# Final layer norm moved from the vector engine to the scalar engine with a wider output ring, and the sort's running count re-based by one

A Trainium2 kernel in raw Bass, reviewed for correctness before it was run.

## The reference

~~~python
import numpy as np
import jax
import jax.numpy as jnp
def _softmax(x, axis=-1):
    return jax.nn.softmax(x, axis=axis)
def _gelu(x):
    return jax.nn.gelu(x, approximate=True)
def _silu(x):
    return jax.nn.silu(x)
def _sigmoid(x):
    return jax.nn.sigmoid(x)
def _layernorm(x, axis=-1, eps=1e-05):
    m = jnp.mean(x, axis=axis, keepdims=True)
    v = jnp.var(x, axis=axis, keepdims=True)
    return (x - m) / jnp.sqrt(v + eps)
def _scatter_add(tgt, idx, src, axis=0):
    return tgt.at[idx].add(src)
def _segment_sum(src, seg, n):
    return jax.ops.segment_sum(src, seg, n)
kernel_name = 'mk_gnn_resnorm_d2_gnn_r8_ed14ac'
def setup_inputs(seed: int=0):
    np.random.seed(seed)
    _w = jnp.asarray
    def _rec_inputs():
        import jax
        import jax.numpy as jnp
        _gk = jax.random.key(seed)
        x = -0.0003713 + 1 * jax.random.normal(jax.random.fold_in(_gk, 1), (6250, 256), jnp.float32)
        _s = jax.random.randint(jax.random.fold_in(_gk, 2), (50000,), 0, 6250, jnp.int32)
        _d = jax.random.randint(jax.random.fold_in(_gk, 3), (50000,), 0, 6250, jnp.int32)
        _loop = jnp.arange(6250, dtype=jnp.int32)
        src = jnp.concatenate([_s, _d, _loop])
        dst = jnp.concatenate([_d, _s, _loop])
        _o = jnp.argsort(dst, stable=True)
        src = src[_o]
        dst = dst[_o]
        edge_type_8 = jax.random.randint(jax.random.fold_in(_gk, 12), (106250,), 0, 8, jnp.int32)
        return (x, src, dst, edge_type_8)
    x, src, dst, edge_type_8 = _rec_inputs()
    def _L0_gnn_setup():
        import jax, jax.numpy as jnp
        import numpy as np
        N_NODES = 6250
        N_EDGES = 100000
        D_IN = 256
        D_OUT = 256
        key = jax.random.key(seed)
        k1, k2, k3, k4 = jax.random.split(key, 4)
        bound = 1.0 / np.sqrt(D_IN)
        vertex_features = jax.random.normal(k1, (N_NODES, D_IN), dtype=jnp.float32)
        edge_index = jax.random.randint(k2, (2, N_EDGES), 0, N_NODES, dtype=jnp.int32)
        w0 = jax.random.uniform(k3, (D_IN, D_OUT), minval=-bound, maxval=bound, dtype=jnp.float32)
        w1 = jax.random.uniform(k4, (D_IN, D_OUT), minval=-bound, maxval=bound, dtype=jnp.float32)
        return {'vertex_features': vertex_features, 'edge_index': edge_index, 'w0': w0, 'w1': w1}
    _L0_gnn_all = _L0_gnn_setup()
    _L0_gnn_in = {k: v for k, v in _L0_gnn_all.items() if k in ('w0', 'w1')}
    del _L0_gnn_all
    def _L1_gnn_setup():
        import jax, jax.numpy as jnp
        import numpy as np
        N, E, R, H, D = (3750, 37500, 8, 8, 32)
        IN_F = 256
        NEG_SLOPE = 0.2
        key = jax.random.key(seed)
        k = jax.random.split(key, 6)
        x = jax.random.normal(k[0], (N, IN_F), dtype=jnp.float32)
        W = jax.random.normal(k[1], (R, H * D, IN_F), dtype=jnp.float32) * 0.05
        attn_src = jax.random.normal(k[2], (H, D), dtype=jnp.float32) * 0.1
        attn_dst = jax.random.normal(k[3], (H, D), dtype=jnp.float32) * 0.1
        edge_index = jax.random.randint(k[4], (2, E), 0, N, dtype=jnp.int64) if jax.config.read('jax_enable_x64') else jax.random.randint(k[4], (2, E), 0, N, dtype=jnp.int32)
        edge_type = jax.random.randint(k[5], (E,), 0, R, dtype=edge_index.dtype)
        return dict(x=x, W=W, attn_src=attn_src, attn_dst=attn_dst, edge_index=edge_index, edge_type=edge_type)
    _L1_gnn_all = _L1_gnn_setup()
    _L1_gnn_in = {k: v for k, v in _L1_gnn_all.items() if k in ('W', 'attn_src', 'attn_dst')}
    del _L1_gnn_all
    return {'x': x, 'src': src, 'dst': dst, 'edge_type_8': edge_type_8, 'L0_gnn_w0': _L0_gnn_in['w0'], 'L0_gnn_w1': _L0_gnn_in['w1'], 'L1_gnn_W': _L1_gnn_in['W'], 'L1_gnn_attn_src': _L1_gnn_in['attn_src'], 'L1_gnn_attn_dst': _L1_gnn_in['attn_dst']}
def reference(x, src, dst, edge_type_8, L0_gnn_w0, L0_gnn_w1, L1_gnn_W, L1_gnn_attn_src, L1_gnn_attn_dst):
    import jax
    import jax.numpy as jnp
    def _L0_gnn_ref(vertex_features, edge_index, w0, w1):
        import jax, jax.numpy as jnp
        import numpy as np
        N_NODES = 6250
        N_EDGES = 100000
        D_IN = 256
        D_OUT = 256
        w0_features = vertex_features @ w0
        w1_features = vertex_features @ w1
        dst, src = (edge_index[0], edge_index[1])
        messages = w1_features[src]
        neighbours = jax.ops.segment_sum(messages, dst, num_segments=vertex_features.shape[0])
        return jax.nn.relu(w0_features + neighbours)
    def _L1_gnn_ref(x, W, attn_src, attn_dst, edge_index, edge_type):
        import jax, jax.numpy as jnp
        import numpy as np
        N, E, R, H, D = (3750, 37500, 8, 8, 32)
        IN_F = 256
        NEG_SLOPE = 0.2
        n = x.shape[0]
        r = W.shape[0]
        h, d = attn_src.shape
        h_all = jnp.einsum('nf,rof->rno', x, W).reshape(r, n, h, d)
        src, dst = (edge_index[0], edge_index[1])
        h_src = h_all[edge_type, src]
        h_dst = h_all[edge_type, dst]
        scores = jnp.einsum('ehd,hd->eh', h_src, attn_src) + jnp.einsum('ehd,hd->eh', h_dst, attn_dst)
        scores = jnp.where(scores > 0, scores, NEG_SLOPE * scores)
        amax = jnp.maximum(jax.ops.segment_max(scores, dst, num_segments=n), 0.0)
        w = jnp.exp(scores - amax[dst])
        denom = jax.ops.segment_sum(w, dst, num_segments=n) + 1e-12
        w = w / denom[dst]
        msg = h_src * w[..., None]
        out = jax.ops.segment_sum(msg, dst, num_segments=n)
        return out.reshape(n, h * d)
    edge_index = jnp.stack([src, dst])
    x = _layernorm(x + _L0_gnn_ref(x, edge_index, L0_gnn_w0, L0_gnn_w1), axis=-1)
    x = _layernorm(x + _L1_gnn_ref(x, L1_gnn_W, L1_gnn_attn_src, L1_gnn_attn_dst, edge_index, edge_type_8), axis=-1)
    return x
_drawn_inputs = setup_inputs
def setup_inputs(seed=0):
    import zlib
    import numpy as np
    out = dict(_drawn_inputs(seed))
    spreads = {}
    factors = {}
    for name, (base, spread) in spreads.items():
        noise = np.random.default_rng([zlib.crc32(name.encode()), seed]).standard_normal(out[name].shape)
        drawn = base * np.exp(spread * noise) if base else spread * noise
        out[name] = jnp.asarray(drawn.astype(out[name].dtype))
    for name, factor in factors.items():
        out[name] = (out[name] * factor).astype(out[name].dtype)
    return out
~~~

## The kernel before

This version passed the check below.

Parts that the change does not touch are left out, as marked.

~~~python
from contextlib import ExitStack
import concourse.bass as bass
from concourse import mybir
P = 128
F32 = mybir.dt.float32
BF16 = mybir.dt.bfloat16
I32 = mybir.dt.int32
ALU = mybir.AluOpType
ACT = mybir.ActivationFunctionType
X = mybir.AxisListType.X
BIG = 1.0e30
NO_NODE = 8191.0
LN_EPS = 1e-5
DEN_EPS = 1e-12
SLOPE = 0.2
def graph_layers(nc, x, xT, src, dst, etype, w0, w1, W, WT, attn_src, attn_dst, out):
    N, D = x.shape
    E = src.shape[0]
    R = W.shape[0]
    H, HD = attn_src.shape
    DC = D // P
    NT = -(-N // P) + 1
    NT += NT % 2
    NP_ = NT * P
    ET = -(-E // P)
    TAIL = E - (ET - 1) * P
    B = P // H
    NB = -(-(ET + NT - 2) // B)
    STEPS = B * NB
    BLK = -(-STEPS // P)
    KP = BLK * P
    FULL = (ET - 1) // P
    REST = (ET - 1) - FULL * P
    RH = R * H
    AW = D + H
    KW = 2 * P + 2
    SLOTS = B + 1
    assert D == H * HD and B * H == P
    BK = NT // 2
    SPAN = 2 * P
    KR = BLK * P
    FULLR = E // KR
    PP = 4
    TB = PP * BLK
    NBT = -(-(-(-E // KR)) // PP)
    HC = P // 2
    WW = (TB * P + BK * (2 * HC - 2)) // HC
    COLS = -(-((E + BK * (P - 1)) // P) // 8) * 8
    NG = COLS // 4
    RING = 8
    OH = COLS // 2
    MASKED = 13
    assert WW <= P and COLS <= KR and OH <= 512 and E <= P * KR and NP_ * 512 < 2 ** 24
    def dram(name, shape, dt):
        return nc.dram_tensor(name, shape, dt, kind="Internal").ap()
# ... lines 56 to 66 left out
    with ExitStack() as ctx:
        def sb(name, shape, dt):
            return ctx.enter_context(nc.sbuf_tensor(name, shape, dt))
        def sem(name):
            return ctx.enter_context(nc.semaphore(name))
        nodes = sb("nodes", [P, NT * AW], F32)
        RW = 25600
        region = sb("region", [P, RW], F32)
        ZW = 4864 + NT * RH
# ... lines 76 to 91 left out
        ps = ctx.enter_context(nc.psum_tensor("ps", [P, 8, 512], F32))
# ... lines 93 to 102 left out
        GA = 13312
# ... lines 104 to 229 left out
        links = [view(edge_z, o + 2 * H * SLOTS * h, 2, H * SLOTS) for h in range(2)]; o += 4 * H * SLOTS
        fore = view(edge_z, o, H, SLOTS); o += H * SLOTS
        back = view(edge_z, o, H * SLOTS + 1); o += H * SLOTS + 1
        picked = [view(edge_z, o + H * SLOTS * n, H * SLOTS) for n in range(2)]; o += 2 * H * SLOTS
        hm = view(edge_z, o, 1); o += 1
        inits = view(edge_z, o, 2); o += 2
        top = view(edge_z, o, H); o += H
        drop = view(edge_z, o, H); o += H
        factor = view(edge_z, o, H); o += H
        fm = view(edge_z, o, H); o += H
        x1_back = [view(edge_z, o + 2 * D * h, 2, D) for h in range(2)]; o += 4 * D
        assert o <= 4864
        o = 0
        den = view(region, o, 2, 2, H); o += 4 * H
        res = [view(region, o + 2 * D * h, 2, D) for h in range(2)]; o += 4 * D
        fin = [view(region, o + D * h, D) for h in range(2)]; o += 2 * D
        names = """pads_set edges_in acol_in w_in iotas setup sort_ps sort_in y_ps y_done y_kept bt_made masked counted v_made
            wd_made cells_made scans places summed wp_made at_made at_filled win_v win_a moved halves_made s_near s_made
            o_ps y_ready segs0 sel0_near sel0_made added0 pool_turns rows_stored firsts_made step_rows steps_stored
            tables_ps tables_out local_out lasts_io feat_kept firsts_io kl_kept links_io links_made wT_in relu_made
            stats_made stats_seen aggr_made veps_made rstd_made xn_made xt_ps xts_made ab_ps ab_copied h_made h_copied
            begun mask_made st_ps st_made b_made prod_made bsel_made z_made zl_made turned sloped run_made
            hm_made lev_ps lev_in swept picked_made fore_made drop_made carry_kept peaked shifted factors fm_made fm_ps
            scaled exps w_turned w_ready aparts sel_made acc_zero msgs segs added den_made rden_made res_made sum_made
            fin_made""".split()
        (pads_set, edges_in, acol_in, w_in, iotas, setup, sort_ps, sort_in, y_ps, y_done, y_kept, bt_made, masked,
         counted, v_made, wd_made, cells_made, scans, places, summed, wp_made, at_made, at_filled, win_v, win_a, moved,
         halves_made, s_near, s_made, o_ps, y_ready, segs0, sel0_near, sel0_made, added0, pool_turns, rows_stored,
         firsts_made, step_rows, steps_stored, tables_ps, tables_out, local_out, lasts_io, feat_kept, firsts_io,
         kl_kept, links_io, links_made, wT_in, relu_made, stats_made, stats_seen, aggr_made, veps_made, rstd_made,
         xn_made, xt_ps, xts_made, ab_ps, ab_copied, h_made, h_copied, begun, mask_made, st_ps, st_made,
         b_made, prod_made, bsel_made, z_made, zl_made, turned, sloped, run_made, hm_made, lev_ps, lev_in, swept,
         picked_made, fore_made, drop_made, carry_kept, peaked, shifted, factors, fm_made, fm_ps, scaled, exps,
         w_turned, w_ready, aparts, sel_made, acc_zero, msgs, segs, added, den_made, rden_made, res_made, sum_made,
         fin_made) = [sem(n) for n in names]
        xt_in = [sem(f"xt_in{h}") for h in range(2)]
        y_stored = [sem(f"y_stored{h}") for h in range(2)]
# ... lines 267 to 270 left out
        x1_in = [sem(f"x1_in{h}") for h in range(2)]
        stored = [sem(f"stored{h}") for h in range(2)]
        h_stored = [sem(f"h_stored{h}") for h in range(2)]
        gath = [[sem(f"gath{s}{q}") for q in range(4)] for s in range(4)]
        block = ctx.enter_context(nc.Block())
        ds = bass.ds
        ITN = NT // 2
        assert NT % 2 == 0
        SU = {}
        PS = {"wab": 1, "counts": 2, "v": 3, "wide": 3, "q": 8, "bucket": 9}
        IN = {"wab": 1, "v": 3, "wide": 7, "q": 9, "w_f": 10, "bucket": 12, "cells": 12}
        def in_pairs(eng, first, end, body):
            with eng.Fori(0, (end - first) // 2) as i:
                for n in range(first, first + 2):
# ... lines 285 to 301 left out
        AT = {"pads": 2, "rows": 12, "firsts": 16, "tiles": 20, "gather": 34, "local": 46, "turn": 50, "edges": 68,
              "square": 76, "borders": 92, "whole": 108, "links": 124}
        @block.vector
        def _(v):
            n = [0]
            def do(ins):
                n[0] += 1
                ins.then_inc(setup, 1)
                v.wait_ge(setup, n[0])
            v.memset(src_i, NT * P).then_inc(pads_set, 1)
            v.memset(dst_i, 0).then_inc(pads_set, 1)
            v.memset(minus_half[:, :], -0.5).then_inc(pads_set, 1)
# ... lines 314 to 350 left out
            do(v.scalar_tensor_tensor(out=v_row, in0=dst_i, scalar=512.0, in1=loc_i, op0=ALU.mult, op1=ALU.add))
            do(v.tensor_scalar(count[0], bt, float(BK), None, ALU.is_lt))
            v.scalar_tensor_tensor(out=v_row, in0=v_row, scalar=1.0, in1=count[0], op0=ALU.add,
                                   op1=ALU.mult).then_inc(v_made, 1)
            v.wait_ge(v_made, 1)
            v.wait_ge(sort_ps, PS["counts"])
            before_p, first_p, past_p, total_p = [ps[:, 7, BK * k:BK * (k + 1)] for k in range(4)]
            each = ones[:, 0:1].to_broadcast([P, BK])
            do(v.tensor_scalar(cols_i, total_p, float(P - 1), None, ALU.add))
            do(v.tensor_scalar(cols_i, cols_i, 7, None, ALU.logical_shift_right))
            do(v.tensor_copy(cols_f, cols_i))
            do(v.tensor_tensor_scan(cols_to, each, cols_f, 0.0, ALU.mult, ALU.add))
            do(v.tensor_tensor(col_at, cols_to, cols_f, ALU.subtract))
            do(v.tensor_scalar(col_128, col_at, float(P), None, ALU.mult))
            do(v.tensor_tensor(ends_i[:, 0, :], first_p, col_128, ALU.add))
            do(v.scalar_tensor_tensor(out=ends_i[:, 1, :], in0=past_p, scalar=float(HC - 1), in1=col_128,
                                      op0=ALU.add, op1=ALU.add))
            do(v.tensor_scalar(ends_i, ends_i, 6, None, ALU.logical_shift_right))
            do(v.tensor_copy(ends_f, ends_i))
            do(v.tensor_tensor(new_f, ends_f[:, 1, :], ends_f[:, 0, :], ALU.subtract))
            do(v.tensor_tensor_scan(wins_to, each, new_f, 0.0, ALU.mult, ALU.add))
            do(v.tensor_tensor(wd[:, 0, :], wins_to, new_f, ALU.subtract))
            do(v.tensor_tensor(base, ends_f[:, 0, :], wd[:, 0, :], ALU.subtract))
            do(v.tensor_copy(wd[:, 1, :], base))
            do(v.tensor_tensor(wd[:, 1, 1:BK], base[:, 1:BK], base[:, 0:BK - 1], ALU.subtract))
            do(v.scalar_tensor_tensor(out=start, in0=base, scalar=float(-HC), in1=before_p, op0=ALU.mult, op1=ALU.add))
            do(v.scalar_tensor_tensor(out=start, in0=start, scalar=-1.0, in1=col_128, op0=ALU.add, op1=ALU.add))
            SU["wd"] = n[0]
            v.wait_ge(masked, MASKED)
            v.wait_ge(counted, BK - MASKED)
            def put(t):
                v.wait_ge(scans, t + 1)
                if t >= 3:
                    v.wait_ge(summed, t - 2)
                v.scalar_tensor_tensor(out=place[t % 3], in0=bt, scalar=float(t), in1=count[t % 2],
                                       op0=ALU.is_equal, op1=ALU.mult).then_inc(places, 1)
            for t in range(BK):
                if t >= 2:
                    v.wait_ge(places, t - 1)
                v.tensor_tensor_scan(count[t % 2], ones[:, 0:1].to_broadcast([P, KR]), masks[t], start[:, t:t + 1],
                                     ALU.mult, ALU.add).then_inc(scans, 1)
                if t >= 1:
                    put(t - 1)
            put(BK - 1)
            v.wait_ge(sort_in, IN["wide"])
            do(v.scalar_tensor_tensor(out=jumps, in0=wide[:, :, 0:BK], scalar=part[:, 0:1], in1=wide[:, :, BK:2 * BK],
                                      op0=ALU.is_le, op1=ALU.mult))
            do(v.tensor_reduce(goes_f, jumps, X, ALU.add))
            do(v.tensor_scalar(goes_i, goes_f, part[:, 0:1], None, ALU.add))
            do(v.tensor_scalar(col_i, goes_i, 1, None, ALU.logical_shift_right))
            do(v.tensor_scalar(odd_i, goes_i, 1, None, ALU.bitwise_and))
            do(v.tensor_copy(goes_col, col_i))
            SU["goes"] = n[0]
            do(v.tensor_copy(sides[:, 1, :], odd_i))
            do(v.tensor_scalar(sides[:, 0, :], sides[:, 1, :], -1.0, 1.0, ALU.mult, ALU.add))
            v.wait_ge(sort_in, IN["q"])
# ... lines 407 to 410 left out
            def places_of(k):
                if k >= 3:
                    v.wait_ge(moved, k - 2)
                tiles = slice(TB * k, TB * k + TB)
                v.tensor_tensor(at[k % 3], iota_row[:, 0:HC].unsqueeze(1).to_broadcast([P, TB, HC]),
                                p_i[:, tiles].unsqueeze(2).to_broadcast([P, TB, HC]), ALU.is_equal).then_inc(at_made, 1)
            def windows_of(k):
                if k >= 4:
# ... lines 419 to 422 left out
            def halves_of(k):
# ... lines 424 to 426 left out
                v.tensor_tensor(halves[k % 2][0:WW, :, :], ps[0:WW, 2 + k % 2, 0:HC].unsqueeze(1).to_broadcast([WW, 2, HC]),
                                sides[0:WW, :, k].unsqueeze(2).to_broadcast([WW, 2, HC]), ALU.mult).then_inc(halves_made, 1)
            for k in range(NBT):
                places_of(k)
# ... lines 431 to 545 left out
            def link_rows():
                NBX = KP // B
# ... lines 548 to 550 left out
                v.tensor_copy(links_x[0:NBX, 0, :, 1:SLOTS],
                              links_c[0:NBX, 0, :].unsqueeze(1).to_broadcast([NBX, H, B])).then_inc(links_made, 1)
                v.tensor_copy(links_x[0:NBX, 1, :, 0:B],
                              links_c[0:NBX, 1, :].unsqueeze(1).to_broadcast([NBX, H, B])).then_inc(links_made, 1)
            bucket_regs = [v.alloc_register(f"bucket{k}") for k in range(16)]
            v.wait_ge(sort_in, IN["bucket"])
            v.wait_ge(y_done, NT)
            def add_columns(g, bucket):
                for u in range(4):
# ... lines 560 to 596 left out
            for h in range(2):
                v.sem_inc(x1_kept[h], 16)
            def normalise(it, par, turns):
                v.wait_ge(rstd_made, it + 1)
                v.wait_ge(xt_ps, it + 1)
                v.wait_ge(x1_kept[par], 16 * (turns + 1))
                for h in range(2):
                    v.tensor_scalar(xn[par][:, h, :], tmp[par][:, h, :], moments[par][:, h, 0:1],
                                    rstd[par][:, h:h + 1], ALU.subtract, ALU.mult).then_inc(xn_made, 1)
            def node_sums(it, par, turns):
                x1 = tmp[par]
                v.wait_ge(xt_in[par], 16 * (turns + 1 + (ITN + 1 - par) // 2))
                v.wait_ge(xn_made, 2 * it + 2)
                v.scalar_tensor_tensor(out=x1, in0=sums0[:, ds(2 * it * D, 2 * D)].rearrange("p (t n) -> p t n", t=2),
                                       scalar=0.0, in1=x_two[par], op0=ALU.max, op1=ALU.add).then_inc(relu_made, 1)
                if not (isinstance(it, int) and it == 0):
                    normalise(it - 1, 1 - par, turns - 1 if par == 0 else turns)
# ... lines 614 to 616 left out
                for h in range(2):
                    v.wait_ge(stats_made, 2 * it + h + 1)
                    v.sem_inc(stats_seen, 1)
                    v.bn_aggr(moments[par][:, h, :], stats[h][:, :]).then_inc(aggr_made, 1)
                v.wait_ge(aggr_made, 2 * it + 2)
                v.tensor_scalar(veps[par][:, :], moments[par][:, :, 1], LN_EPS, None, ALU.add).then_inc(veps_made, 1)
            node_sums(0, 0, 0)
            in_pairs(v, 1, ITN, node_sums)
# ... lines 625 to 641 left out
            def mask(b):
                v.tensor_tensor(tmask[b % 2], type_t[:, ds(B * b, B)].unsqueeze(2).to_broadcast([P, B, R]),
                                iota8[:, :].unsqueeze(1).to_broadcast([P, B, R]), ALU.is_equal).then_inc(mask_made, 1)
            def select(b, q):
                g = 4 * b + q
# ... lines 647 to 689 left out
            def batch(i):
# ... lines 691 to 701 left out
                if c:
                    v.wait_ge(z_made, i + 1)
                    v.scalar_tensor_tensor(out=z_c[h], in0=z_c[h], scalar=SLOPE, in1=z_c[h],
                                           op0=ALU.mult, op1=ALU.max).then_inc(zl_made, 1)
                if o:
                    weigh(i - 2, 3)
# ... lines 708 to 719 left out
                if c:
                    v.wait_ge(sloped, i + 1)
                    v.wait_ge(kl_in[h], 16 * (i // 2 + 1))
                    v.tensor_tensor_scan(run, kl[h][:, 0:P], s_row[h], 0.0, ALU.mult, ALU.max).then_inc(run_made, 1)
                if o:
                    add_sum(i - 2, 3, 0, halves_at[i - 2, 1][4])
                if c:
                    v.tensor_tensor_reduce(out=led, in0=kl[h][:, P + 2:KW], in1=s_row[h], scale=1.0, scalar=0.0,
                                           op0=ALU.mult, op1=ALU.max, accum_out=hm).then_inc(hm_made, 1)
                if a:
                    weigh(i - 1, 0)
# ... lines 731 to 740 left out
                if c:
# ... lines 742 to 744 left out
                    v.tensor_tensor_scan(fore.rearrange("p h k -> p (h k)"), links_at[:, 0, :], lev_A, 0.0,
                                         ALU.mult, ALU.max).then_inc(swept, 1)
                if a:
                    rescale(i - 1, halves_at[i - 1, 0][0])
                if c:
                    v.tensor_tensor_scan(back[:, 0:H * SLOTS][:, ::-1], links_at[:, 1, :][:, ::-1], lev_H[:, ::-1], 0.0,
                                         ALU.mult, ALU.max).then_inc(swept, 1)
                if a:
                    add_sum(i - 1, 0, 0, halves_at[i - 1, 0][0])
# ... lines 754 to 772 left out
                if c:
                    pick_end(1)
                    v.tensor_tensor(top, carry, back[:, 0:H * SLOTS].rearrange("p (h k) -> p h k", h=H)[:, :, 0],
                                    ALU.max).then_inc(drop_made, 1)
                if c:
                    v.wait_ge(picked_made, 2 * i + 2)
                    v.tensor_tensor_scan(peak, kl[h][:, 0:P], s_row[h], inits[:, 0:1], ALU.mult,
                                         ALU.max).then_inc(fore_made, 1)
                if a:
                    add_sum(i - 1, 1, 0, halves_at[i - 1, 0][4])
                if c:
                    v.wait_ge(drop_made, 2 * i + 1)
                    v.tensor_tensor(drop, carry, top, ALU.subtract).then_inc(drop_made, 1)
                    v.wait_ge(fore_made, i + 1)
                    v.tensor_tensor_scan(peak[:, ::-1], kl[h][:, 1:P + 1][:, ::-1], peak[:, ::-1], inits[:, 1:2],
                                         ALU.mult, ALU.max).then_inc(peaked, 1)
                if a:
                    add_sum(i - 1, 1, 1, halves_at[i - 1, 0][5])
                if c:
                    v.wait_ge(peaked, i + 3)
                    v.tensor_tensor(s_row[h], s_row[h], peak, ALU.subtract).then_inc(shifted, 1)
                if a:
                    weigh(i - 1, 2)
                    add_sum(i - 1, 1, 2, halves_at[i - 1, 0][6])
                if p:
                    select(i + 1, 3)
                if c:
                    v.wait_ge(drop_made, 2 * i + 2)
                    v.tensor_copy(carry, fore[:, :, B]).then_inc(carry_kept, 1)
                if p:
                    selected(i + 1, 3)
                if a:
                    add_sum(i - 1, 1, 3, halves_at[i - 1, 0][7])
                if is_batch(i + 2):
                    mask(i + 2)
                if c:
                    v.wait_ge(factors, i + 1)
                    v.tensor_scalar(fm, factor, 1.0, ident[:, 0:1], ALU.subtract, ALU.mult).then_inc(fm_made, 1)
            in_batches(batch)
            v.wait_ge(added, STEPS + 4)
            for h in range(2):
                v.sem_inc(stored[h], 16)
            v.sem_inc(fin_made, 4)
            def finish(it, par):
                v.wait_ge(rstd_made, ITN + it + 1)
                for h in range(2):
                    v.wait_ge(stored[h], 16 * (it + 1))
                    v.tensor_scalar(fin[h], res[par][:, h, :], moments[par][:, h, 0:1], rstd[par][:, h:h + 1],
                                    ALU.subtract, ALU.mult).then_inc(fin_made, 1)
            def residual_sums(it, par, turns):
                x2 = res[par]
                two = acc[:, ds(2 * it * AW, 2 * AW)].rearrange("p (t n) -> p t n", t=2)
                v.tensor_scalar(den[:, 0, :, :], two[:, :, D:AW], DEN_EPS, None, ALU.add).then_inc(den_made, 1)
                v.wait_ge(den_made, it + 1)
                v.reciprocal(den[:, 1, :, :], den[:, 0, :, :]).then_inc(rden_made, 1)
                v.wait_ge(rden_made, it + 1)
                v.wait_ge(fin_made, 2 * it + 2)
                v.tensor_tensor(x2.rearrange("p t (h d) -> p t h d", h=H),
                                two[:, :, 0:D].rearrange("p t (h d) -> p t h d", h=H),
                                den[:, 1, :, :].unsqueeze(3).to_broadcast([P, 2, H, HD]), ALU.mult).then_inc(res_made, 1)
                if not (isinstance(it, int) and it == 0):
                    finish(it - 1, 1 - par)
                v.wait_ge(res_made, it + 1)
                v.wait_ge(x1_in[par], 16 * (turns + 1))
                v.tensor_tensor(x2, x2, x1_back[par], ALU.add).then_inc(sum_made, 1)
                v.wait_ge(sum_made, it + 3)
                for h in range(2):
                    v.bn_stats(stats[h][:, :], x2[:, h, :]).then_inc(stats_made, 1)
                for h in range(2):
                    v.wait_ge(stats_made, 2 * (ITN + it) + h + 1)
                    v.sem_inc(stats_seen, 1)
                    v.bn_aggr(moments[par][:, h, :], stats[h][:, :]).then_inc(aggr_made, 1)
                v.wait_ge(aggr_made, 2 * (ITN + it) + 2)
                v.tensor_scalar(veps[par][:, :], moments[par][:, :, 1], LN_EPS, None, ALU.add).then_inc(veps_made, 1)
            residual_sums(0, 0, 0)
            in_pairs(v, 1, ITN, residual_sums)
            finish(ITN - 1, (ITN - 1) % 2)
        @block.sync
        def _(sp):
            sp.wait_ge(pads_set, 2)
            for a, arr in ((src_i, src), (dst_i, dst)):
                sp.dma_start(a[0:FULLR, :], arr[0:FULLR * KR].rearrange("(p e) -> p e", e=KR)).then_inc(edges_in, 16)
                sp.dma_start(a[FULLR:FULLR + 1, 0:E - FULLR * KR],
                             arr[FULLR * KR:E].rearrange("(p e) -> p e", p=1)).then_inc(edges_in, 16)
            for a, att in enumerate((attn_src, attn_dst)):
                sp.dma_start(acol[:, a, :], att.rearrange("h d -> (h d)").rearrange("(c p) -> p c", p=P),
                             allow_slow_non_contiguous=True).then_inc(acol_in, 16)
            sp.dma_start(w_nat, W.rearrange("r (c p) f -> p r c f", p=P)).then_inc(w_in, 16)
            for a, w in enumerate((w1, w0)):
                sp.dma_start(w01[:, :, a * D:(a + 1) * D], w.rearrange("(c p) n -> p c n", p=P)).then_inc(w_in, 16)
            def load_chunk(it):
                if it >= 2:
# ... lines 865 to 934 left out
            def keep_nodes(it):
                par = it % 2
                sp.wait_ge(xn_made, 2 * it + 6)
                sp.dma_start(x1_d[2 * it * P:2 * it * P + 2 * P, :].rearrange("(t p) n -> p t n", p=P),
                             xn[par]).then_inc(x1_kept[par], 16)
            assert (2 * ITN - 1) * P > N - P and N <= (2 * ITN - 1) * P
            load_nodes(0)
            load_nodes(1)
# ... lines 943 to 945 left out
            keep_nodes(ITN - 2)
            keep_nodes(ITN - 1)
            sp.wait_ge(begun, 1)
            def load_steps(b, par):
                sp.wait_ge(st_ps, 4 * b + 4)
                sp.dma_start(feat[par][0:3, :], feat_d[:, ds(B * P * b, B * P)]).then_inc(feat_in[par], 16)
                sp.wait_ge(peaked, b + 1)
                sp.dma_start(kl[par], kl_d[ds(P * b, P), :]).then_inc(kl_in[par], 16)
                sp.dma_start(links[par].rearrange("p a n -> p (a n)"),
                             level_d[ds(b, 1), :].rearrange("a n -> (a n)").partition_broadcast(P)).then_inc(links_in[par], 16)
            in_pairs(sp, 0, NB, lambda b, par, turns: load_steps(b, par))
            def load_x1(it, par):
                sp.wait_ge(sum_made, it + 1)
                sp.dma_start(x1_back[par], x1_d[ds(2 * it * P, 2 * P), :]
                             .rearrange("(t p) n -> p t n", p=P)).then_inc(x1_in[par], 16)
            def store_out(it):
                for h in range(2):
                    sp.wait_ge(fin_made, 2 * it + h + 5)
                    sp.dma_start(out[ds((2 * it + h) * P, P), :], fin[h]).then_inc(stored[h], 16)
            load_x1(0, 0)
            load_x1(1, 1)
            def last_pair(it, par, turns):
                load_x1(it, par)
                store_out(it - 2)
            in_pairs(sp, 2, ITN, last_pair)
            store_out(ITN - 2)
            sp.wait_ge(fin_made, NT - 2 + 5)
            sp.dma_start(out[(NT - 2) * P:N, :], fin[0][0:N - (NT - 2) * P, :]).then_inc(stored[0], 16)
            sp.wait_ge(stored[0], 16 * ((NT - 2) // 2 + 2))
            sp.wait_ge(stored[1], 16 * ((NT - 2) // 2 + 1))
        @block.gpsimd
        def _(g):
            g.iota(it_i, [[1, KR]], base=0, channel_multiplier=0).then_inc(iotas, 1)
            g.iota(pt_i, [[0, 1]], base=0, channel_multiplier=1).then_inc(iotas, 1)
            g.wait_ge(places, 1)
            g.tensor_copy(q_row, place[0]).then_inc(summed, 1)
            for t in range(1, BK):
                g.wait_ge(places, t + 1)
                g.wait_ge(summed, t)
                g.tensor_tensor(q_row, q_row, place[t % 3], ALU.add).then_inc(summed, 1)
            g.wait_ge(sort_in, IN["v"])
            for k in range(NBT):
                g.wait_ge(at_made, k + 1)
                g.tensor_tensor(at[k % 3], at[k % 3], v_col[:, TB * k:TB * k + TB].unsqueeze(2).to_broadcast([P, TB, HC]),
                                ALU.mult).then_inc(at_filled, 1)
            node_bound = g.snap(g.to_reg(NP_ - 1))
            row_bound = g.snap(g.to_reg(NP_ * R - 1))
            def gather_columns(c):
                if c >= RING:
                    g.wait_ge(segs0, 4 * (c - RING) + 4)
                g.sem_inc(pool_turns, 1)
                for u in range(4):
                    k = 4 * c + u
# ... lines 999 to 1017 left out
            def inverse_deviation(it, par):
                g.wait_ge(veps_made, it + 1)
                g.tensor_tensor(rstd[par][:, :], veps[par][:, :], minus_half[:, :], ALU.pow).then_inc(rstd_made, 1)
            in_pairs(g, 0, ITN, lambda it, par, turns: inverse_deviation(it, par))
            for h in range(2):
                g.wait_ge(h_stored[h], 16 * (ITN + 1))
            ha_rows = ha_d.rearrange("n (r w) -> (n r) w", w=AW)
            def gather(b, s):
                for q in range(4):
                    g.wait_ge(segs, B * b + 4 * q + 4)
                    g.sem_inc(pool_turns, 1)
                    for u in range(4):
                        k = 4 * q + u
                        g.indirect_dma_start(rows[s][:, k, :], None, ha_rows,
                                             bass.IndirectOffsetOnAxis(ap=idx_t[:, B * b + k:B * b + k + 1], axis=0),
                                             bounds_check=row_bound, oob_is_err=True).then_inc(gath[s][q], 16)
            g.wait_ge(begun, 1)
            for b in range(NB):
                gather(b, b % 4)
            def finish(it, par, turns):
                g.wait_ge(veps_made, ITN + it + 1)
                g.tensor_tensor(rstd[par][:, :], veps[par][:, :], minus_half[:, :], ALU.pow).then_inc(rstd_made, 1)
            in_pairs(g, 0, ITN, finish)
        @block.scalar
        def _(a):
            a.wait_ge(setup, SU["iotas"])
            a.wait_ge(bt_made, 1)
            for t in range(MASKED, BK):
                k = t - MASKED
                if k >= 2:
                    a.wait_ge(counted, k - 1)
                a.activation(place[1 + k % 2], bt, ACT.Abs, bias=iota_row[:, t:t + 1], scale=-1.0).then_inc(s_near, 1)
                a.wait_ge(s_near, k + 1)
                a.activation(masks[t], place[1 + k % 2], ACT.Relu, bias=ones[:, 0:1], scale=-1.0,
                             accum_out=cnt[:, t:t + 1]).then_inc(counted, 1)
            a.wait_ge(sort_ps, PS["wab"])
            wps = ps[:, 6, 0:DC * 2 * RH].rearrange("p (c r a h) -> p c r a h", c=DC, r=R, a=2)
            for c in range(DC):
# ... lines 1056 to 1084 left out
            def windows_of(k):
# ... lines 1086 to 1091 left out
                last.then_inc(s_near, 1)
                a.wait_ge(s_near, BK - MASKED + k // 4 + 1 + max(k - 2, 0))
                a.activation(to, to, ACT.Relu, bias=ones[:, 0:1], scale=-1.0).then_inc(win_a, 1)
            def columns_of(k):
                if k >= 2:
                    a.wait_ge(o_ps, k - 1)
                a.activation(S_c[k % 2], iota_c, ACT.Abs, bias=goes_col[:, k:k + 1], scale=-1.0).then_inc(s_near, 1)
                a.wait_ge(s_near, BK - MASKED + k + 1 + (k + 6) // 4)
                a.activation(S_c[k % 2], S_c[k % 2], ACT.Relu, bias=ones[:, 0:1], scale=-1.0).then_inc(s_made, 1)
            a.wait_ge(setup, SU["goes"])
            windows_of(0)
# ... lines 1103 to 1114 left out
            def column_one_hots(c):
# ... lines 1116 to 1122 left out
                a.activation(sel0[c % 4].rearrange("p u n -> p (u n)"), sel0[c % 4].rearrange("p u n -> p (u n)"), ACT.Relu,
                             bias=ones[:, 0:1], scale=-1.0).then_inc(sel0_made, 1)
            def turned_tables(b):
                a.wait_ge(tables_ps, b + 1)
# ... lines 1127 to 1141 left out
            def copy_tables(it):
                for h in range(2):
# ... lines 1144 to 1154 left out
                    a.wait_ge(ab_copied, tile + 2)
                    a.dma_start(ha_d[ds(tile * P, P), :], h_out[h].rearrange("p r w -> p (r w)")).then_inc(h_stored[h], 16)
            def node_pair(it, par, turns):
                copy_nodes(it - 1, 1 - par)
                copy_tables(it - 2)
# ... lines 1160 to 1176 left out
            def one_hots(b, q):
                a.wait_ge(aparts, 4 * b + q + 1)
                a.wait_ge(segs, B * b + 4 * q + 52)
                a.activation(sel[q].rearrange("p u e -> p (u e)"), apart[q % 2].rearrange("p u e -> p (u e)"), ACT.Relu,
                             bias=ones[:, 0:1], scale=-1.0).then_inc(sel_made, 1)
            def batch(i):
                h = i % 2
# ... lines 1184 to 1206 left out
                if summing:
                    one_hots(i - 1, 2)
                    distances(i - 1, 3)
                if is_batch(i + 2):
                    node_rows(i + 2, 0)
                if summing:
                    one_hots(i - 1, 3)
                if c:
                    a.wait_ge(drop_made, 2 * i + 2)
                    a.activation(factor, drop, ACT.Exp).then_inc(factors, 1)
                    a.wait_ge(shifted, i + 1)
                    a.activation(e_row, s_row[h], ACT.Exp).then_inc(exps, 1)
                    a.wait_ge(w_turned, i + 1)
                    a.copy(rows[i % 4][:, :, D:AW], ps[:, 7, 0:P].rearrange("p (k h) -> p k h", k=B)).then_inc(w_ready, 1)
            in_batches(batch)
        @block.tensor
        def _(t):
            t.wait_ge(setup, SU["blk"])
            t.wait_ge(w_in, 48)
            for fc in range(DC):
                for r in range(R):
                    for c in range(DC):
                        mm = t.matmul(ps[:, 6, fc * 2 * RH + r * 2 * H:fc * 2 * RH + (r + 1) * 2 * H],
                                      lhsT=w_nat[:, r, c, fc * P:(fc + 1) * P], rhs=blk[:, c, :],
                                      start=(c == 0), stop=(c == DC - 1))
            mm.then_inc(sort_ps, 1)
            t.wait_ge(masked, MASKED)
            t.wait_ge(counted, BK - MASKED)
            for n, lhsT in enumerate((earlier, batch_first, batch_past, ones[:, 0:1].to_broadcast([P, P]))):
                mm = t.matmul(ps[:, 7, BK * n:BK * n + BK], lhsT=lhsT, rhs=cnt, start=True, stop=True)
            mm.then_inc(sort_ps, 1)
# ... lines 1238 to 1245 left out
            for n in range(4):
                for k in range(8 * n, 8 * n + 8):
                    mm = t.matmul(ps[:, 4 + n, 2 * BK * (k - 8 * n):2 * BK * (k - 8 * n) + 2 * BK],
                                  lhsT=ident[:, PP * k:PP * k + 1].to_broadcast([P, P]),
                                  rhs=wd.rearrange("p a n -> p (a n)"), start=True, stop=True)
                mm.then_inc(sort_ps, 1)
            for tile in range(NT):
# ... lines 1253 to 1260 left out
                mm.then_inc(y_ps, 1)
            t.wait_ge(summed, BK)
            t.wait_ge(sort_in, IN["wide"])
            turn_rows(q_row, 6).then_inc(sort_ps, 1)
            def move(k):
                t.wait_ge(at_filled, k + 1)
# ... lines 1267 to 1282 left out
            for k in range(NBT):
                move(k)
                if k == 1:
                    t.wait_ge(setup, SU["bucket"])
                    t.wait_ge(y_done, NT)
                    for b in range(BLK):
                        mm = t.matmul(ps[0:1, b // 4, (b % 4) * P:(b % 4) * P + P], lhsT=b_f[:, b:b + 1], rhs=ident[:, :],
# ... lines 1290 to 1339 left out
            def tables(it, par):
                t.wait_ge(xts_made, it + 2)
                for h in range(2):
# ... lines 1343 to 1353 left out
                    mm.then_inc(ab_ps, 1)
            def node_pair(it, par, turns):
                turn_nodes(it - 1, 1 - par)
                tables(it - 2, par)
# ... lines 1358 to 1361 left out
            tables(ITN - 1, (ITN - 1) % 2)
            t.wait_ge(h_copied, 4 * NT + 4)
            t.wait_ge(ab_copied, NT + 1)
            t.wait_ge(begun, 1)
            t.sem_inc(st_ps, 8)
# ... lines 1367 to 1444 left out
def kernel(x, src, dst, edge_type_8, L0_gnn_w0, L0_gnn_w1, L1_gnn_W, L1_gnn_attn_src, L1_gnn_attn_dst):
# ... lines 1446 to 1459 left out
    aps = {k: nc.dram_tensor(k + "_in", a.shape, mybir.dt.from_np(a.dtype), kind="ExternalInput").ap()
           for k, a in arrays.items()}
    out = nc.dram_tensor("out", (n, d), F32, kind="ExternalOutput").ap()
# ... lines 1463 to 1466 left out
~~~

## The change

The last normalisation leaves VectorE. GpSimd forms `rstd`, `minus_mean` and `shift`, ScalarE computes `Identity(x * rstd + shift)`, and VectorE goes straight on to the next pair of tiles. `fin` grows from two to four tiles so that a pair can be normalised while the preceding pair is still being stored, which also removes the semaphore presets. In the sort, the per-bucket scan becomes an add and max over `masks[t]` alone, and the minus one moves out of `start` into GpSimd's first write of `q_row`.

~~~diff
--- before.py
+++ after.py
@@ -241,9 +241,11 @@
         assert o <= 4864
         o = 0
         den = view(region, o, 2, 2, H); o += 4 * H
         res = [view(region, o + 2 * D * h, 2, D) for h in range(2)]; o += 4 * D
-        fin = [view(region, o + D * h, D) for h in range(2)]; o += 2 * D
+        fin = [view(region, o + D * h, D) for h in range(4)]; o += 4 * D
+        minus_mean = [view(region, o + 2 * h, 2) for h in range(2)]; o += 4
+        shift = [view(region, o + 2 * h, 2) for h in range(2)]; o += 4
         names = """pads_set edges_in acol_in w_in iotas setup sort_ps sort_in y_ps y_done y_kept bt_made masked counted v_made
             wd_made cells_made scans places summed wp_made at_made at_filled win_v win_a moved halves_made s_near s_made
             o_ps y_ready segs0 sel0_near sel0_made added0 pool_turns rows_stored firsts_made step_rows steps_stored
             tables_ps tables_out local_out lasts_io feat_kept firsts_io kl_kept links_io links_made wT_in relu_made
@@ -373,9 +375,9 @@
             do(v.tensor_tensor(base, ends_f[:, 0, :], wd[:, 0, :], ALU.subtract))
             do(v.tensor_copy(wd[:, 1, :], base))
             do(v.tensor_tensor(wd[:, 1, 1:BK], base[:, 1:BK], base[:, 0:BK - 1], ALU.subtract))
             do(v.scalar_tensor_tensor(out=start, in0=base, scalar=float(-HC), in1=before_p, op0=ALU.mult, op1=ALU.add))
-            do(v.scalar_tensor_tensor(out=start, in0=start, scalar=-1.0, in1=col_128, op0=ALU.add, op1=ALU.add))
+            do(v.tensor_tensor(start, start, col_128, ALU.add))
             SU["wd"] = n[0]
             v.wait_ge(masked, MASKED)
             v.wait_ge(counted, BK - MASKED)
             def put(t):
@@ -386,10 +388,10 @@
                                        op0=ALU.is_equal, op1=ALU.mult).then_inc(places, 1)
             for t in range(BK):
                 if t >= 2:
                     v.wait_ge(places, t - 1)
-                v.tensor_tensor_scan(count[t % 2], ones[:, 0:1].to_broadcast([P, KR]), masks[t], start[:, t:t + 1],
-                                     ALU.mult, ALU.add).then_inc(scans, 1)
+                v.tensor_tensor_scan(count[t % 2], masks[t], masks[t], start[:, t:t + 1],
+                                     ALU.add, ALU.max).then_inc(scans, 1)
                 if t >= 1:
                     put(t - 1)
             put(BK - 1)
             v.wait_ge(sort_in, IN["wide"])
@@ -809,30 +811,20 @@
                     v.wait_ge(factors, i + 1)
                     v.tensor_scalar(fm, factor, 1.0, ident[:, 0:1], ALU.subtract, ALU.mult).then_inc(fm_made, 1)
             in_batches(batch)
             v.wait_ge(added, STEPS + 4)
-            for h in range(2):
-                v.sem_inc(stored[h], 16)
-            v.sem_inc(fin_made, 4)
-            def finish(it, par):
-                v.wait_ge(rstd_made, ITN + it + 1)
-                for h in range(2):
-                    v.wait_ge(stored[h], 16 * (it + 1))
-                    v.tensor_scalar(fin[h], res[par][:, h, :], moments[par][:, h, 0:1], rstd[par][:, h:h + 1],
-                                    ALU.subtract, ALU.mult).then_inc(fin_made, 1)
             def residual_sums(it, par, turns):
                 x2 = res[par]
                 two = acc[:, ds(2 * it * AW, 2 * AW)].rearrange("p (t n) -> p t n", t=2)
                 v.tensor_scalar(den[:, 0, :, :], two[:, :, D:AW], DEN_EPS, None, ALU.add).then_inc(den_made, 1)
                 v.wait_ge(den_made, it + 1)
                 v.reciprocal(den[:, 1, :, :], den[:, 0, :, :]).then_inc(rden_made, 1)
                 v.wait_ge(rden_made, it + 1)
-                v.wait_ge(fin_made, 2 * it + 2)
+                if not isinstance(it, int) or it >= 2:
+                    v.wait_ge(fin_made, 2 * it - 2)
                 v.tensor_tensor(x2.rearrange("p t (h d) -> p t h d", h=H),
                                 two[:, :, 0:D].rearrange("p t (h d) -> p t h d", h=H),
                                 den[:, 1, :, :].unsqueeze(3).to_broadcast([P, 2, H, HD]), ALU.mult).then_inc(res_made, 1)
-                if not (isinstance(it, int) and it == 0):
-                    finish(it - 1, 1 - par)
                 v.wait_ge(res_made, it + 1)
                 v.wait_ge(x1_in[par], 16 * (turns + 1))
                 v.tensor_tensor(x2, x2, x1_back[par], ALU.add).then_inc(sum_made, 1)
                 v.wait_ge(sum_made, it + 3)
@@ -844,10 +836,10 @@
                     v.bn_aggr(moments[par][:, h, :], stats[h][:, :]).then_inc(aggr_made, 1)
                 v.wait_ge(aggr_made, 2 * (ITN + it) + 2)
                 v.tensor_scalar(veps[par][:, :], moments[par][:, :, 1], LN_EPS, None, ALU.add).then_inc(veps_made, 1)
             residual_sums(0, 0, 0)
-            in_pairs(v, 1, ITN, residual_sums)
-            finish(ITN - 1, (ITN - 1) % 2)
+            residual_sums(1, 1, 0)
+            in_pairs(v, 2, ITN, residual_sums)
         @block.sync
         def _(sp):
             sp.wait_ge(pads_set, 2)
             for a, arr in ((src_i, src), (dst_i, dst)):
@@ -957,29 +949,29 @@
             def load_x1(it, par):
                 sp.wait_ge(sum_made, it + 1)
                 sp.dma_start(x1_back[par], x1_d[ds(2 * it * P, 2 * P), :]
                              .rearrange("(t p) n -> p t n", p=P)).then_inc(x1_in[par], 16)
-            def store_out(it):
+            def store_out(it, par):
                 for h in range(2):
-                    sp.wait_ge(fin_made, 2 * it + h + 5)
-                    sp.dma_start(out[ds((2 * it + h) * P, P), :], fin[h]).then_inc(stored[h], 16)
+                    sp.wait_ge(fin_made, 2 * it + h + 1)
+                    sp.dma_start(out[ds((2 * it + h) * P, P), :], fin[2 * par + h]).then_inc(stored[h], 16)
             load_x1(0, 0)
             load_x1(1, 1)
             def last_pair(it, par, turns):
                 load_x1(it, par)
-                store_out(it - 2)
+                store_out(it - 2, par)
             in_pairs(sp, 2, ITN, last_pair)
-            store_out(ITN - 2)
-            sp.wait_ge(fin_made, NT - 2 + 5)
-            sp.dma_start(out[(NT - 2) * P:N, :], fin[0][0:N - (NT - 2) * P, :]).then_inc(stored[0], 16)
-            sp.wait_ge(stored[0], 16 * ((NT - 2) // 2 + 2))
-            sp.wait_ge(stored[1], 16 * ((NT - 2) // 2 + 1))
+            store_out(ITN - 2, (ITN - 2) % 2)
+            sp.wait_ge(fin_made, NT - 1)
+            sp.dma_start(out[(NT - 2) * P:N, :], fin[2 * ((ITN - 1) % 2)][0:N - (NT - 2) * P, :]).then_inc(stored[0], 16)
+            sp.wait_ge(stored[0], 16 * ((NT - 2) // 2 + 1))
+            sp.wait_ge(stored[1], 16 * ((NT - 2) // 2))
         @block.gpsimd
         def _(g):
             g.iota(it_i, [[1, KR]], base=0, channel_multiplier=0).then_inc(iotas, 1)
             g.iota(pt_i, [[0, 1]], base=0, channel_multiplier=1).then_inc(iotas, 1)
             g.wait_ge(places, 1)
-            g.tensor_copy(q_row, place[0]).then_inc(summed, 1)
+            g.tensor_scalar(q_row, place[0], -1.0, None, ALU.add).then_inc(summed, 1)
             for t in range(1, BK):
                 g.wait_ge(places, t + 1)
                 g.wait_ge(summed, t)
                 g.tensor_tensor(q_row, q_row, place[t % 3], ALU.add).then_inc(summed, 1)
@@ -1035,10 +1027,17 @@
             for b in range(NB):
                 gather(b, b % 4)
             def finish(it, par, turns):
                 g.wait_ge(veps_made, ITN + it + 1)
+                if not isinstance(it, int) or it >= 2:
+                    g.wait_ge(fin_made, 2 * it - 2)
                 g.tensor_tensor(rstd[par][:, :], veps[par][:, :], minus_half[:, :], ALU.pow).then_inc(rstd_made, 1)
-            in_pairs(g, 0, ITN, finish)
+                g.tensor_scalar(minus_mean[par], moments[par][:, :, 0], -1.0, None, ALU.mult).then_inc(rstd_made, 1)
+                g.wait_ge(rstd_made, ITN + 3 * it + 2)
+                g.tensor_tensor(shift[par], minus_mean[par], rstd[par][:, :], ALU.mult).then_inc(rstd_made, 1)
+            finish(0, 0, 0)
+            finish(1, 1, 0)
+            in_pairs(g, 2, ITN, finish)
         @block.scalar
         def _(a):
             a.wait_ge(setup, SU["iotas"])
             a.wait_ge(bt_made, 1)
@@ -1218,8 +1217,18 @@
                     a.activation(e_row, s_row[h], ACT.Exp).then_inc(exps, 1)
                     a.wait_ge(w_turned, i + 1)
                     a.copy(rows[i % 4][:, :, D:AW], ps[:, 7, 0:P].rearrange("p (k h) -> p k h", k=B)).then_inc(w_ready, 1)
             in_batches(batch)
+            def normalise(it, par, turns):
+                a.wait_ge(rstd_made, ITN + 3 * it + 3)
+                for h in range(2):
+                    if not isinstance(it, int) or it >= 2:
+                        a.wait_ge(stored[h], 16 * (it - 1))
+                    a.activation(fin[2 * par + h], res[par][:, h, :], ACT.Identity, bias=shift[par][:, h:h + 1],
+                                 scale=rstd[par][:, h:h + 1]).then_inc(fin_made, 1)
+            normalise(0, 0, 0)
+            normalise(1, 1, 0)
+            in_pairs(a, 2, ITN, normalise)
         @block.tensor
         def _(t):
             t.wait_ge(setup, SU["blk"])
             t.wait_ge(w_in, 48)
~~~

## The check

The check is the build for the chip, then a run in the instruction-level simulator with its race detector on. The run must end, and the outputs must be finite and agree with the reference within bounds. The ways it can end:

A. it passes
B. a data race: two accesses to the same memory (SBUF, PSUM or DRAM) that nothing orders, a PSUM bank conflict among them
C. a semaphore race: a wait that different increments can meet, or an increment or clear that is not ordered with a wait and can change what the wait sees
D. deadlock or hang: instructions wait on each other for ever, whether the build finds the cycle, the simulator stops, or the run times out
E. NaN or inf turns up in an output or on the way
F. wrong values: finite, but they differ from the reference by more than the check allows
G. a read of memory that was never written or still holds another tile's data, or an access out of bounds
H. the build refuses the kernel: no space, an operand or instruction that the hardware rules do not allow, or a check of the builder such as low-precision accumulation
I. the chip stops the program with an error

## The review, before the run

Sizes: N=6250 gives NT=50, ITN=25, BK=25, HC=64; E=106250 gives KR=896.

**Scan.** The state is now `max(mask + state, mask)`, which equals the old sum only if the state is never negative. `start` equals 64·wd0 plus (first + col_128 − 64·floor((first + col_128)/64)) plus (before − first). Every term is non-negative, so the max does nothing. Safe, taking `batch_first` as its name suggests.

**Minus one.** Each real edge lies in one bucket, so a single −1 in `q_row` is right. Padding slots now hold −1 instead of 0. Their `v_row` is zeroed by `bt < BK`, so `at` times `v_col` is zero wherever they point. The number of `do` steps is unchanged, so the `SU` values hold.

**rstd_made.** Phase one leaves 25. Each later trip adds three, all from GpSimd in order. GpSimd's own wait for `ITN + 3 * it + 2` covers `rstd` and `minus_mean`. ScalarE's wait for `ITN + 3 * it + 3` covers `shift`. Safe.

**res, moments, veps, rstd, shift, minus_mean.** All are reused by parity. Both VectorE and GpSimd wait for `fin_made >= 2 * it - 2`, which means `normalise(it - 2)` has finished. That in turn implies GpSimd's trip it−2 finished. For trips 0 and 1, VectorE's phase-one order covers the reuse. Safe.

**fin_made.** Only ScalarE increments it, two per trip from zero. `store_out` waits for `2 * it + h + 1`. The last tile waits for 49 = 2·24+1 and uses `fin[0]`. Correct.

**Loops and progress.** `in_pairs` from 2 to 25 has an odd length, as SyncE's loop already had. The `turns` value should be it//2; its definition is not shown. `load_x1(it)` needs only the sum of trip it−2, so there is no cycle of waits. Final store totals are 25·16 and 24·16, matching the last two waits.

**Region.** The views now end at 2088 of 25600 words. First writes follow VectorE's wait on `added`, through `veps_made` and `rstd_made`. Edge-phase users should be ordered by that, though part of the layout is hidden.

**Numerics.** `x * rstd − mean * rstd` is harmless at these magnitudes. `Identity` with per-partition scale and bias is an ordinary ACTIVATE.

**stored: the least trusted place.** There are four `fin` tiles but still two semaphores, `stored[h]`, each now serving both parities. ScalarE guards reuse with `a.wait_ge(stored[h], 16 * (it - 1))`.

Take it=2, h=0. ScalarE wants `fin[0]`, which store 0 is reading, and waits for `stored[0] >= 16`. `normalise(1)` has no `stored` wait, so it fills `fin[2]` and raises `fin_made` to 3. SyncE then issues store 1 with `.then_inc(stored[h], 16)`. SyncE waits for `sum_made` and `fin_made` between the two stores, never for `stored`. Both DMAs can therefore be in flight on one semaphore.

The Trainium skill's DMA page says that completion on one issuing engine is not FIFO, and that each participating engine adds its share separately. It asks for one semaphore per in-flight slot. Sixteen can thus be a mix of shares from store 0 and store 1, and `fin[0]` may be overwritten while store 0 still reads it. The same holds on every later trip.

The old version was sound. It waited for `16 * (it + 1)` with a preset of 16, so store it−1 had fully landed before `fin[h]` was refilled and the next store could be issued. Only one store per semaphore was ever open. Other double-buffered transfers in this kernel, such as `x1_in[par]`, `kl_in[par]` and `x1_kept[par]`, keep a semaphore per parity. Here `stored` needed four.

The race detector should reject this wait as one that different increments can meet. It might instead report the overwrite of `fin` as a data race. It would pass only if same-queue DMAs counted as ordered.

Chances: A 0.15, B 0.08, C 0.68, D 0.02, E 0.01, F 0.03, G 0.01, H 0.02, I 0.00.

Forecast: C

## The result

The version failed with a semaphore race.

~~~text
SemaphoreRace: Activation (I-32539) waits for semaphore $217 stored0 >= 16, which can be met by SP (I-24352) (incremented it to 16) and also by SP (I-24388) (incremented it to 32): on hardware the wait may pass after either.
~~~

## The repair

A later version passed the same check. Against the failing version:

~~~diff
--- before.py
+++ after.py
@@ -947,30 +947,30 @@
                              level_d[ds(b, 1), :].rearrange("a n -> (a n)").partition_broadcast(P)).then_inc(links_in[par], 16)
             in_pairs(sp, 0, NB, lambda b, par, turns: load_steps(b, par))
             def load_x1(it, par):
                 sp.wait_ge(sum_made, it + 1)
                 sp.dma_start(x1_back[par], x1_d[ds(2 * it * P, 2 * P), :]
                              .rearrange("(t p) n -> p t n", p=P)).then_inc(x1_in[par], 16)
             def store_out(it, par):
                 for h in range(2):
                     sp.wait_ge(fin_made, 2 * it + h + 1)
-                    sp.dma_start(out[ds((2 * it + h) * P, P), :], fin[2 * par + h]).then_inc(stored[h], 16)
+                    sp.dma_start(out[ds((2 * it + h) * P, P), :], fin[2 * par + h]).then_inc(stored[par], 16)
             load_x1(0, 0)
             load_x1(1, 1)
             def last_pair(it, par, turns):
                 load_x1(it, par)
                 store_out(it - 2, par)
             in_pairs(sp, 2, ITN, last_pair)
             store_out(ITN - 2, (ITN - 2) % 2)
             sp.wait_ge(fin_made, NT - 1)
             sp.dma_start(out[(NT - 2) * P:N, :], fin[2 * ((ITN - 1) % 2)][0:N - (NT - 2) * P, :]).then_inc(stored[0], 16)
-            sp.wait_ge(stored[0], 16 * ((NT - 2) // 2 + 1))
-            sp.wait_ge(stored[1], 16 * ((NT - 2) // 2))
+            sp.wait_ge(stored[0], 32 * (ITN // 2) + 16)
+            sp.wait_ge(stored[1], 32 * (ITN // 2))
         @block.gpsimd
         def _(g):
             g.iota(it_i, [[1, KR]], base=0, channel_multiplier=0).then_inc(iotas, 1)
             g.iota(pt_i, [[0, 1]], base=0, channel_multiplier=1).then_inc(iotas, 1)
             g.wait_ge(places, 1)
             g.tensor_scalar(q_row, place[0], -1.0, None, ALU.add).then_inc(summed, 1)
             for t in range(1, BK):
                 g.wait_ge(places, t + 1)
                 g.wait_ge(summed, t)
@@ -1216,19 +1216,19 @@
                     a.wait_ge(shifted, i + 1)
                     a.activation(e_row, s_row[h], ACT.Exp).then_inc(exps, 1)
                     a.wait_ge(w_turned, i + 1)
                     a.copy(rows[i % 4][:, :, D:AW], ps[:, 7, 0:P].rearrange("p (k h) -> p k h", k=B)).then_inc(w_ready, 1)
             in_batches(batch)
             def normalise(it, par, turns):
                 a.wait_ge(rstd_made, ITN + 3 * it + 3)
                 for h in range(2):
                     if not isinstance(it, int) or it >= 2:
-                        a.wait_ge(stored[h], 16 * (it - 1))
+                        a.wait_ge(stored[par], 32 * turns)
                     a.activation(fin[2 * par + h], res[par][:, h, :], ACT.Identity, bias=shift[par][:, h:h + 1],
                                  scale=rstd[par][:, h:h + 1]).then_inc(fin_made, 1)
             normalise(0, 0, 0)
             normalise(1, 1, 0)
             in_pairs(a, 2, ITN, normalise)
         @block.tensor
         def _(t):
             t.wait_ge(setup, SU["blk"])
             t.wait_ge(w_in, 48)
~~~

## Which parts matter

Each of these was run through the same check:

- only the part of the repair at lines 956 to 956 (from `sp.dma_start(out[ds((2 * it + h) * P, P), :], fin[2 * par + h]).then_i`) of the failing version: failed with a semaphore race, as before
- only the part of the repair at lines 966 to 967 (from `sp.wait_ge(stored[0], 16 * ((NT - 2) // 2 + 1))`) of the failing version: failed with a semaphore race, as before
- only the part of the repair at lines 1225 to 1225 (from `a.wait_ge(stored[h], 16 * (it - 1))`) of the failing version: failed with a semaphore race ("SemaphoreRace: SP (I-24362) increments semaphore 218:stored1 from 32 to 48 and is not ordered after Activation (I-32550)'s wait for it >= 32, which can be met by SP (I-24398) (incremented it to 32) and also by this update: on hardware the wait may pass after either.")
- the repair without its part at lines 956 to 956 (from `sp.dma_start(out[ds((2 * it + h) * P, P), :], fin[2 * par + h]).then_i`) of the failing version: failed with a semaphore race ("SemaphoreRace: SP (I-24362) increments semaphore 218:stored1 from 32 to 48 and is not ordered after Activation (I-32550)'s wait for it >= 32, which can be met by SP (I-24398) (incremented it to 32) and also by this update: on hardware the wait may pass after either.")
- the repair without its part at lines 966 to 967 (from `sp.wait_ge(stored[0], 16 * ((NT - 2) // 2 + 1))`) of the failing version: passed the check
- the repair without its part at lines 1225 to 1225 (from `a.wait_ge(stored[h], 16 * (it - 1))`) of the failing version: failed with a semaphore race, as before

## Why

**The fault.** The change doubles `fin` to four tiles, indexed `fin[2 * par + h]`. It keeps two semaphores indexed by `h` alone: every trip's store ends in `.then_inc(stored[h], 16)`. ScalarE guards reuse with `a.wait_ge(stored[h], 16 * (it - 1))`. Tiles of both parities therefore report on one semaphore.

**How the message arises.** The preset on `stored` is gone, so counting starts at zero. `stored[0]` receives 16 from the h=0 store of each trip. A wait for 16 on it occurs only at it=2, h=0, since 16·(2−1)=16. ScalarE is about to refill `fin[0]` there.

The store of trip 0 brings the count to 16 and the store of trip 1 brings it to 32. `normalise(1, 1, 0)` has no `stored` wait, so it raises `fin_made` to 3 without waiting for store 0. SyncE then issues the trip 1 store. Between the two stores SyncE waits only on `fin_made` and `sum_made`. Neither the landing of store 0 nor ScalarE's it=2 wait orders the second store.

Both DMAs can be open while ScalarE waits for 16, so the increments of either may meet it. The tool names exactly these two updates. By the same arithmetic, at later trips store it−1 can be open beside store it−2.

**What the repair does.** Line 956 now counts on `stored[par]`, and line 1225 waits for `32 * turns` on it. At it=2 the wait is `stored[0] >= 32`, the sum of both stores of trip 0. The next increment of `stored[0]` is the trip 2, h=0 store. That store needs `fin_made` 5, which ScalarE produces only after this wait. When ScalarE waits at h=0, nothing beyond those 32 can have been issued on that semaphore. The h=1 wait repeats a value already reached. This cures the fault, because the count can only mean that both tiles of that parity have been stored.

**Both lines are needed.**
- Line 956 alone still fails with a semaphore race. ScalarE's it=2, h=0 wait for 16 could then be met by either store of trip 0.
- Line 1225 alone fails on `stored1`. With per-`h` counting, the h=1 stores of trips 0 and 1 bring it to 32. ScalarE's wait for 32 on it belongs to it=3. The trip 2, h=1 store takes it to 48, and that store waits for `fin_made` 6, which `normalise(2)` supplies before the it=3 wait. The repair without line 956 gives the same message.
- The repair without line 1225 fails as before.

**What has no part in it.** Lines 966 to 967 change only the spelling. With NT=50 and ITN=25 the old waits are 16·25=400 and 16·24=384. The new ones are 32·12+16=400 and 32·12=384. The repair without them passed. The edits to the scan, to `start`, to `q_row` and to GpSimd's `finish` are untouched by the repair and are in the version that passed.

**Not settled.** The message text for line 956 alone, and for the repair without line 1225, is not printed. So it is not shown which wait those runs stopped on.

## On a chip

Yes, it could: the Trainium skill's DMA page says each DMA engine adds its share on its own, and that two DMAs in flight on one semaphore can fill the count before the earlier one has landed. ScalarE could then overwrite a `fin` tile that its earlier store is still reading, and rows of `out` would silently take values from another pair of tiles. This rests on that page and the code; no chip run of this kernel is shown.

## The review in hindsight

The review was right in letter and place. The deciding step was to take it=2, h=0 and ask what SyncE waits for between store 0 and store 1: "SyncE waits for `sum_made` and `fin_made` between the two stores, never for `stored`." The tool's message names those two increments of `stored0` and that wait for 16. Comparing with the old version's preset and `16 * (it + 1)` also showed why the earlier form was sound.

One statement went too far: "Here `stored` needed four." The passing version keeps two, indexed by `par`, and waits for both tiles of the pair as one sum, 32 per turn. What was needed is that no store outside the awaited total can be issued before that total has landed. Here the two stores of a pair share a semaphore, the wait asks for both, and the next store on it comes after that wait.

## What to carry to other kernels

When a buffer ring is deepened, re-index its completion semaphores with it: `fin` went from two to four tiles while `stored` stayed keyed by `h`, and the check refused a wait on it. For each wait on a DMA semaphore, list every DMA that can have been issued on it by then; if its value is less than the total of them all, find what else makes it safe, such as an earlier wait on the same engine that already reached the value, or treat it as a race. Where several DMAs share a semaphore, check that the wait asks for their full sum and that the next increment depends on that wait or on those DMAs having landed. Change the increment and its wait together, since either half of this repair alone still raced.
